# A change to a kernel

A Trainium2 kernel in raw Bass. Each change is traced through the code before it is run; then its result is given, and at the end why.

## The inputs

From the reference program:

~~~python
kernel_name = 'mk_gnn_preln_d2_gnn_r8_5cfd81'
~~~

The reference program's inputs, by name, type and shape:

~~~text
x: float32 [6250, 128]
src: int32 [206250]
dst: int32 [206250]
edge_attr_128: float32 [206250, 128]
edge_weight: float32 [206250]
L0_gnn_kernel: float32 [128, 128]
L0_gnn_bias: float32 [128]
L1_gnn_W_fwd: float32 [256, 128]
L1_gnn_b_fwd: float32 [128]
L1_gnn_W_back: float32 [256, 128]
L1_gnn_b_back: float32 [128]
L1_gnn_gamma: float32 [128]
L1_gnn_beta: float32 [128]
~~~

## The kernel

This version passes the check below. Parts that the changes do not touch are left out, as marked.

~~~python
from contextlib import ExitStack
import numpy as np
import concourse.bass as bass
from concourse import mybir
F32 = mybir.dt.float32
BF16 = mybir.dt.bfloat16
I16 = mybir.dt.int16
I32 = mybir.dt.int32
ALU = mybir.AluOpType
ACT = mybir.ActivationFunctionType
AX_X = mybir.AxisListType.X
N = 6250
E = 206250
F = 128
P = 128
NP, NT = 125, 50
J = 8
GE = P * J
NG = 2 * -(-E // (2 * GE))
EP = NG * GE
FULL = E // GE
EC = EP // P
ROWFULL, ROWTAIL = divmod(E, EC)
TAILP, TAILJ = divmod(E - FULL * GE, J)
PADKEY = N
SPARE = N + 1
ROWS = 6400
REC = 4
K = 4
LN_EPS = 1e-5
AGG_EPS = 1e-7
SLOPE = 0.01
WJ = 2 * J
SLOTS = 64
STEP = 4
NEAR = 16 * -(-(E // STEP + 1) // 16)
TILES = ROWS // P
HI = -(-N // P)
SUPER = TILES // 2
PAIRS = P
HH = 2 * HI
ROUND = 12582912.0
NODE_CUTS = (slice(0, 120), slice(120, NP))
EDGE_CUTS = (slice(0, 112), slice(112, ROWFULL))
def semaphores(nc, ctx, prefix):
    taken = []
    def sem(name):
        taken.append(nc.alloc_semaphore(prefix + name))
        return taken[-1]
    def clear():
        nc.clear_and_free_semaphores(taken)
        nc.all_engine_barrier()
    ctx.callback(clear)
    return sem
class Net:
    pass
def setup_and_degrees(nc, d):
    with ExitStack() as ctx:
        sb = lambda name, shape, dt=F32: ctx.enter_context(nc.sbuf_tensor(name, shape, dt))
        sem = semaphores(nc, ctx, "setup_")
        CUT = 10
# ... lines 62 to 67 left out
        rec = sb("rec", [P, NG, REC, J])
# ... lines 69 to 106 left out
        step = sem("step")
        stored = sem("stored")
        cleared = sem("cleared")
        AT, THEN = 20, 36
        SECTIONS = ((1, AT, "offsets"), (AT, THEN, "deviations"), (THEN, NG // 4, None))
        block = ctx.enter_context(nc.Block())
        @block.sync
        def _(sp):
# ... lines 115 to 139 left out
            sp.dma_start(groups(d.dst_offset), rel16[:]).then_inc(stored, 16)
            sp.dma_start(d.rec.rearrange("g p r -> p g r"), rec[:].rearrange("p g r j -> p g (r j)")).then_inc(stored, 16)
            sp.wait_ge(g_ready, 1)
            for cut in NODE_CUTS:
# ... lines 144 to 147 left out
        def _(pool):
            nc.gpsimd.memset(d.ident[:], 0.0).then_inc(ident_ready, 1)
            nc.gpsimd.memset(d.ones[:], 1.0).then_inc(iota_ready, 1)
            nc.gpsimd.iota(iota_i[:], pattern=[[1, P]], base=0, channel_multiplier=0).then_inc(iota_ready, 1)
            nc.gpsimd.iota(d.part_i[:], pattern=[[0, J]], base=0, channel_multiplier=1).then_inc(iota_ready, 1)
            pool.wait_ge(ident_ready, 1)
            nc.gpsimd.affine_select(out=d.ident[:], in_=d.ident[:], compare_op=ALU.not_equal, fill=1.0, base=0,
# ... lines 155 to 161 left out
        def _(act):
            act.wait_ge(x_in, 32)
            for t in range(NT):
                if t >= 2:
                    act.wait_ge(sums_ready, t - 1)
                nc.scalar.activation(scratch[:, t % 2, :], x[:, t, :], ACT.Copy, accum_out=stat[:, 0, t:t + 1]).then_inc(sums_ready, 1)
            act.wait_ge(mean_ready, 1)
            for t in range(NT):
                act.wait_ge(sums_ready, NT + t - 1)
                nc.scalar.activation(scratch[:, t % 2, :], x[:, t, :], ACT.Square, bias=stat[:, 0, t:t + 1], accum_out=stat[:, 1, t:t + 1]).then_inc(sums_ready, 1)
            act.wait_ge(var_ready, 1)
            nc.scalar.activation(stat[:, 2, :], stat[:, 1, :], ACT.Sqrt).then_inc(std_ready, 1)
# ... lines 174 to 179 left out
        def _(dve):
            count = [0]
            def link(ins):
                count[0] += 1
                ins.then_inc(done, 1)
                dve.wait_ge(done, count[0])
# ... lines 186 to 213 left out
            nc.vector.tensor_copy(w_parts[:, 2, :, :], twice(row_f[:]))
            nc.vector.tensor_copy(numbers[:], d.iota[:]).then_inc(parts_ready, 1)
            dve.wait_ge(parts_ready, 1)
            def offsets():
                dve.wait_ge(base_ready, 1)
                link(nc.vector.tensor_copy(base_b[:], spread[:, 0:NG]))
                nc.vector.tensor_copy(d.base_i[:], base_b[0:1, :])
                nc.vector.tensor_tensor(rel_f, dst_f, base_b[:].unsqueeze(2).to_broadcast([P, NG, J]), ALU.subtract).then_inc(rec_ready, 1)
                dve.wait_ge(rec_ready, 1)
                nc.vector.tensor_copy(rel16[:], rel_f).then_inc(rec_ready, 1)
# ... lines 224 to 228 left out
                dve.wait_ge(sums_ready, NT)
                nc.vector.tensor_scalar(stat[:, 0, :], stat[:, 0, :], -1.0 / F, None, ALU.mult).then_inc(mean_ready, 1)
            def deviations():
                dve.wait_ge(wide_summed, 1)
                nc.vector.tensor_scalar(d.windowed[:], spread[0:1, 256:257], 0.5, None, ALU.is_lt)
                dve.wait_ge(sums_ready, 2 * NT)
                nc.vector.tensor_scalar(stat[:, 1, :], stat[:, 1, :], 1.0 / F, LN_EPS, ALU.mult, ALU.add).then_inc(var_ready, 1)
                dve.wait_ge(std_ready, 1)
                link(nc.vector.reciprocal(stat[:, 1, :], stat[:, 2, :]))
                nc.vector.tensor_tensor(stat[:, 0, :], stat[:, 0, :], stat[:, 1, :], ALU.mult).then_inc(scale_ready, 1)
            def one_hots(i, h):
                n = 2 * i + h
                pair = lambda t, width: t[:, bass.ds(WJ * n, WJ), :].unsqueeze(2).to_broadcast([P, WJ, width // 2, 2])
                counted = lambda width: numbers[:, 0:width].rearrange("p (c two) -> p c two", two=2).unsqueeze(1).to_broadcast([P, WJ, width // 2, 2])
                for m, cols in enumerate((col_w[:, h, :, 3, :], col_hot[:, h, :, :])):
                    nc.vector.tensor_tensor(in_twos(cols), counted(NT), pair(col_of[:, m, :, :], NT), ALU.is_equal).then_inc(step, 1)
                    nc.vector.tensor_tensor(in_twos(row_hot[:, h, m, :, :]), counted(P), pair(row_of[:, m, :, :], P), ALU.is_equal)
                dve.wait_ge(step, 2 * n + 1)
                for part in range(3):
                    last = nc.vector.tensor_tensor(in_twos(col_w[:, h, :, part, :]), in_twos(col_w[:, h, :, 3, :]), pair(w_parts[:, part, :, :], NT), ALU.mult)
                last.then_inc(hot_ready, 1)
            one_hots(0, 0)
# ... lines 251 to 266 left out
            for part in range(3):
                link(nc.vector.tensor_tensor(deg[:], deg[:], hist[0:NP, part * NT:(part + 1) * NT], ALU.add))
            link(nc.vector.tensor_scalar(has_edge[:], deg[:], 0.0, None, ALU.is_gt))
            nc.vector.tensor_scalar(deg[:], deg[:], 1e-30, None, ALU.max).then_inc(var_ready, 1)
            dve.wait_ge(std_ready, 2)
            link(nc.vector.reciprocal(stat[:, 0, :], stat[:, 2, :]))
            link(nc.vector.tensor_tensor(d.dinv[:], stat[:, 0, :], has_edge[:], ALU.mult))
            dve.wait_ge(normed, NT)
            nc.vector.tensor_tensor(x[:], x[:], d.dinv[:].unsqueeze(2).to_broadcast([NP, NT, F]), ALU.mult).then_inc(g_ready, 1)
        @block.tensor
        def _(pe):
            def offsets():
                pe.wait_ge(rec_in, 16 * 3)
                pe.wait_ge(iota_ready, 3)
                nc.tensor.matmul(spread[:, 0:NG], d.ones[0:1, :], dst_f[0:1, :, 0], start=True, stop=True).then_inc(base_ready, 1)
                pe.wait_ge(wide_ready, 1)
                nc.tensor.matmul(spread[0:1, 256:257], wide[:, 2:3], d.ones[:, 0:1], start=True, stop=True).then_inc(wide_summed, 1)
            def chunks(i, h, first, last):
                pe.wait_ge(hot_ready, 2 * i + h + 1)
                for j in range(WJ):
                    ends = dict(start=first and j == 0, stop=last and j == WJ - 1)
                    nc.tensor.matmul(hist[:, 0:4 * NT], row_hot[:, h, 0, j, :], col_w[:, h, j, :, :].rearrange("p s n -> p (s n)"), **ends)
                    done_with = nc.tensor.matmul(hist_dst[:, 0:NT], row_hot[:, h, 1, j, :], col_hot[:, h, j, :], **ends)
                done_with.then_inc(hist_ready if last else hot_used, 1)
            chunks(0, 0, True, False)
            chunks(0, 1, False, False)
            for begin, end, then in SECTIONS:
                with pe.Fori(begin, end) as i:
                    chunks(i, 0, False, False)
                    chunks(i, 1, False, False)
                if then == "offsets":
                    offsets()
            chunks(NG // 4, 0, False, True)
def edge_pass(nc, d, name, rows_from, row_at, key_row, tables, weighted=False, attr=False, window_sums=False):
    width = tables[0].shape[1]
    windowed = row_at is None
    key_lin = (d.src_key, d.dst_key)[key_row]
    with ExitStack() as ctx:
        sb = lambda nm, shape, dt=F32: ctx.enter_context(nc.sbuf_tensor(f"{name}_{nm}", shape, dt))
        sem = semaphores(nc, ctx, name + "_")
        rec = sb("rec", [P, 2, REC, J])
        key_b = sb("key_b", [P, 2, P, J], I16)
        same = sb("same", [P, 2, J, P])
        earlier = sb("earlier", [P, J, P])
        before = sb("before", [P, J])
        to_f = sb("to_f", [P, J])
        to_i = sb("to_i", [P, 2, J], I32)
        pay = sb("pay", [P, 2, J, F])
        sums = sb("sums", [P, 2, J, width])
        if not windowed:
            at_i = sb("at_i", [P, 2, J], I32)
            rows = sb("rows", [P, 2, J, F])
        if attr:
            attrs = sb("attrs", [P, 2, J, F])
        if windowed:
            rel_b = sb("rel_b", [P, 2, P, J], BF16)
            window = sb("window", [P, 2, F])
            spread_hot = sb("spread_hot", [P, 2, J, P])
            sum_hot = sb("sum_hot", [P, 2, J, P])
        B = 4
        bank, row_bank, win_bank = d.bank[0:B], d.bank[4:6], d.bank[6:8]
        rec_in = [sem(f"rec_in{h}") for h in range(2)]
        key_in = [sem(f"key_in{h}") for h in range(2)]
        at_in = [sem(f"at_in{h}") for h in range(2)]
        attr_in = [sem(f"attr_in{h}") for h in range(2)]
        tail_in = sem("tail_in")
        rel_in = [sem(f"rel_in{h}") for h in range(2)]
        window_in = [sem(f"window_in{h}") for h in range(2)]
        rows_in = [[sem(f"rows_in{h}_{j}") for j in range(J)] for h in range(2)] if not windowed else None
        spread_ready, same_ready, sum_ready = sem("spread_ready"), sem("same_ready"), sem("sum_ready")
        step, to_ready = sem("step"), sem("to_ready")
        row_ready = sem("row_ready")
        paid = sem("paid")
        summed = sem("summed")
        group_done = sem("group_done")
        window_added = sem("window_added")
        staged = sem("staged")
        turns, load_turns = sem("turns"), sem("load_turns")
        added = [sem(f"added{k}") for k in range(K)]
        per_table = J // K
        LAST = NG // 2 - 1
        block = ctx.enter_context(nc.Block())
        def loop(eng, half):
            half(0, 0, True)
            half(0, 1, True)
            with eng.Fori(1, LAST) as i:
                half(i, 0, False)
                half(i, 1, False)
            half(LAST, 0, False)
            half(LAST, 1, False)
        def group_at(g):
            return slice(g * GE, (g + 1) * GE) if isinstance(g, int) else bass.ds(g * GE, GE)
        @block.sync
        def _(sp):
            def half(i, h, first):
                g = 2 * i + h
                if not first:
                    sp.wait_ge(to_ready, g - 1)
                    sp.sem_inc(load_turns, 1)
                    sp.wait_ge(paid, J * (g - 1))
                    sp.sem_inc(load_turns, 1)
                everywhere = lambda a: a[group_at(g)].rearrange("(o e) -> o e", o=1).to_broadcast([P, GE])
                flat = lambda t: t[:, h, :, :].rearrange("p q j -> p (q j)")
                sp.dma_start(rec[:, h, :, :].rearrange("p r j -> p (r j)"),
                             d.rec[bass.ds(g, 1), :, :].rearrange("o p r -> (o p) r")).then_inc(rec_in[h], 16)
                if windowed:
                    sp.dma_start(flat(rel_b), everywhere(d.dst_offset)).then_inc(rel_in[h], 16)
                sp.dma_start(flat(key_b), everywhere(key_lin)).then_inc(key_in[h], 16)
                if not first:
                    sp.wait_ge(group_done, g - 1)
                    sp.sem_inc(load_turns, 1)
                if windowed:
                    base = sp.value_load(d.base_i[0:1, bass.ds(g, 1)], min_val=0, max_val=N)
                    sp.dma_start(window[:, h, :], rows_from[bass.ds(base, P), :]).then_inc(window_in[h], 16)
                if not windowed:
                    sp.dma_start(at_i[:, h, :], row_at[group_at(g)].rearrange("(p j) -> p j", j=J)).then_inc(at_in[h], 16)
                if attr and not (isinstance(g, int) and g == FULL):
                    sp.dma_start(flat(attrs), d.edge_attr[group_at(g), :].rearrange("(p j) f -> p (j f)", j=J)).then_inc(attr_in[h], 16)
                if attr and isinstance(g, int) and g == FULL:
                    at = g * GE + TAILP * J
                    sp.dma_start(flat(attrs[0:TAILP]), d.edge_attr[g * GE:at, :].rearrange("(p j) f -> p (j f)", j=J)).then_inc(attr_in[h], 16)
                    sp.dma_start(attrs[TAILP:TAILP + 1, h, 0:TAILJ, :].rearrange("p j f -> p (j f)"),
                                 d.edge_attr[at:E, :].rearrange("(p j) f -> p (j f)", p=1)).then_inc(tail_in, 16)
            loop(sp, half)
        @block.gpsimd
        def _(pool):
            def gather(i, h, j, first):
# ... lines 394 to 399 left out
                        pool.wait_ge(group_done, g - 1)
                        pool.wait_ge(paid, J * (g - 1))
                    pool.sem_inc(turns, 1)
                nc.gpsimd.indirect_dma_start(
                    out=rows[:, h, j, :], out_offset=None, in_=rows_from,
                    in_offset=bass.IndirectOffsetOnAxis(ap=at_i[:, h, j:j + 1], axis=0)).then_inc(rows_in[h][j], 16)
            def scatter(i, h, j, first):
                g = 2 * i + h
                if j == 0:
                    pool.wait_ge(to_ready, g + 1)
                pool.wait_ge(staged, J * g + j + 1)
                if not (first and h == 0 and j < K):
                    pool.wait_ge(added[j % K], 16 * (per_table * g + j // K))
                pool.sem_inc(turns, 1)
                nc.gpsimd.indirect_dma_start(
                    out=tables[j % K], out_offset=bass.IndirectOffsetOnAxis(ap=to_i[:, h, j:j + 1], axis=0),
                    in_=sums[:, h, j, :], in_offset=None, compute_op=ALU.add).then_inc(added[j % K], 16)
            for j in range(J):
                gather(0, 0, j, True)
            for j in range(J):
                gather(0, 1, j, True)
                scatter(0, 0, j, True)
            with pool.Fori(1, NG // 2) as i:
                for j in range(J):
                    gather(i, 0, j, False)
                    scatter(i - 1, 1, j, False)
                for j in range(J):
                    gather(i, 1, j, False)
                    scatter(i, 0, j, False)
            for j in range(J):
                scatter(LAST, 1, j, False)
            for k in range(K):
                pool.wait_ge(added[k], 16 * per_table * NG)
        @block.vector
        def _(dve):
            def add_window(g, h):
                dve.wait_ge(group_done, g + 1)
                base = dve.value_load(d.base_i[0:1, bass.ds(g, 1)], min_val=0, max_val=N)
                if not isinstance(g, int) or g > 0:
                    dve.wait_ge(window_added, g)
                at = bass.ds(base, P)
                nc.vector.tensor_tensor(d.attr_sums[:, at], d.attr_sums[:, at], win_bank[h][:, 0:P], ALU.add).then_inc(window_added, 1)
            def half(i, h, first):
                g = 2 * i + h
                dve.wait_ge(rec_in[h], 16 * (i + 1))
                if not first:
                    dve.wait_ge(group_done, g - 1)
                per_edge = lambda r: rec[:, h, r, :].unsqueeze(2).to_broadcast([P, J, P])
                by_chunk = lambda t: t[:, h, :, :].rearrange("p q j -> p j q")
                if windowed:
                    dve.wait_ge(rel_in[h], 16 * (i + 1))
                    nc.vector.tensor_scalar(spread_hot[:, h, :, :], by_chunk(rel_b), d.part[:, 0:1], None, ALU.is_equal).then_inc(spread_ready, 1)
                dve.wait_ge(key_in[h], 16 * (i + 1))
                nc.vector.tensor_tensor(same[:, h, :, :], by_chunk(key_b), per_edge(key_row), ALU.is_equal).then_inc(same_ready, 1)
                if windowed:
                    nc.vector.tensor_tensor(sum_hot[:, h, :, :], d.iota[:].unsqueeze(1).to_broadcast([P, J, P]), per_edge(2),
                                            ALU.is_equal).then_inc(sum_ready, 1)
                dve.wait_ge(same_ready, g + 1)
                nc.vector.tensor_tensor(earlier[:], same[:, h, :, :], d.before_me[:].unsqueeze(1).to_broadcast([P, J, P]), ALU.mult).then_inc(step, 1)
                nc.vector.tensor_tensor(to_f[:], d.spare[:], rec[:, h, key_row, :], ALU.subtract)
                dve.wait_ge(step, 5 * g + 1)
                nc.vector.reduce_sum(before[:], earlier[:], AX_X).then_inc(step, 1)
                dve.wait_ge(step, 5 * g + 2)
                nc.vector.tensor_scalar(before[:], before[:], 0.0, None, ALU.is_gt).then_inc(step, 1)
                dve.wait_ge(step, 5 * g + 3)
                nc.vector.tensor_tensor(to_f[:], to_f[:], before[:], ALU.mult).then_inc(step, 1)
                dve.wait_ge(step, 5 * g + 4)
                nc.vector.tensor_tensor(to_f[:], to_f[:], rec[:, h, key_row, :], ALU.add).then_inc(step, 1)
                dve.wait_ge(step, 5 * g + 5)
                if not first:
                    for k in range(K):
                        dve.wait_ge(added[k], 16 * per_table * (g - 1))
                nc.vector.tensor_copy(to_i[:, h, :], to_f[:]).then_inc(to_ready, 1)
                dve.wait_ge(to_ready, g + 1)
                if windowed and not (first and h == 0):
                    add_window(g - 1, 1 - h)
            loop(dve, half)
            if windowed:
                add_window(NG - 1, 1)
        @block.tensor
        def _(pe):
            def half(i, h, first):
                g = 2 * i + h
                def spread(j):
                    if not windowed or j >= J:
                        return
                    if not (first and h == 0 and j < 2):
                        pe.wait_ge(paid, J * g + j - 1)
                    nc.tensor.matmul(row_bank[j % 2][:, 0:F], spread_hot[:, h, j, :], window[:, h, :], start=True, stop=True).then_inc(row_ready, 1)
                if windowed:
                    pe.wait_ge(spread_ready, g + 1)
                    pe.wait_ge(window_in[h], 16 * (i + 1))
                spread(0)
                spread(1)
                pe.wait_ge(same_ready, g + 1)
                if windowed:
                    pe.wait_ge(sum_ready, g + 1)
                    if not first:
                        pe.wait_ge(window_added, g - 1)
                if attr:
                    pe.wait_ge(attr_in[h], 16 * (i + 1))
                    if isinstance(i, int) and g == FULL:
                        pe.wait_ge(tail_in, 16)
                for j in range(J):
                    ends = dict(start=(j == 0), stop=(j == J - 1))
                    if window_sums:
                        nc.tensor.matmul(win_bank[h][:, 0:P], attrs[:, h, j, :], sum_hot[:, h, j, :], **ends)
                    pe.wait_ge(paid, J * g + j + 1)
                    if not (first and h == 0 and j < B):
                        pe.wait_ge(staged, J * g + j + 1 - B)
                    last = nc.tensor.matmul(bank[j % B][:, 0:F], same[:, h, j, :], pay[:, h, j, :], start=True, stop=True)
                    if attr:
                        last = nc.tensor.matmul(bank[j % B][:, F:2 * F], same[:, h, j, :], attrs[:, h, j, :], start=True, stop=True)
                    last.then_inc(summed, 1)
                    spread(j + 2)
                pe.wait_ge(summed, J * (g + 1))
                pe.sem_inc(group_done, 1)
            loop(pe, half)
        @block.scalar
        def _(act):
            def half(i, h, first):
                g = 2 * i + h
                def make_pay(j):
                    if j >= J:
                        return
                    if j == 0:
                        act.wait_ge(rec_in[h], 16 * (i + 1))
                        if not first:
                            act.wait_ge(group_done, g - 1)
                    if windowed:
                        act.wait_ge(row_ready, J * g + j + 1)
                        row = row_bank[j % 2][:, 0:F]
                    else:
                        act.wait_ge(rows_in[h][j], 16 * (i + 1))
                        row = rows[:, h, j, :]
                    if weighted:
                        nc.scalar.activation(pay[:, h, j, :], row, ACT.Copy, scale=rec[:, h, 3, j:j + 1]).then_inc(paid, 1)
                    else:
                        nc.scalar.copy(pay[:, h, j, :], row).then_inc(paid, 1)
                make_pay(0)
                for j in range(J):
                    make_pay(j + 1)
                    act.wait_ge(summed, J * g + j + 1)
                    if not first:
                        act.wait_ge(added[j % K], 16 * (per_table * (g - 2) + j // K + 1))
                    nc.scalar.copy(sums[:, h, j, :], bank[j % B][:, 0:width]).then_inc(staged, 1)
            loop(act, half)
def gcn_nodes(nc, d):
    with ExitStack() as ctx:
        sb = lambda name, shape, dt=F32: ctx.enter_context(nc.sbuf_tensor("n1_" + name, shape, dt))
        sem = semaphores(nc, ctx, "n1_")
        HT = NT // 2
        PB = 3
# ... lines 553 to 561 left out
        EC = E // NP
# ... lines 563 to 598 left out
        def _(sp):
            def load_part(n):
                r, k = divmod(n, K)
                if n >= PB:
                    sp.wait_ge(part_used, n - PB + 1)
                for cut in NODE_CUTS:
                    sp.dma_start(part[cut, n % PB, :, :], half(nodes(d.tab_gcn[k]), r)[cut, :, 0:F]).then_inc(part_in[n % PB], 16)
# ... lines 606 to 620 left out
            sp.dma_start(w[:], d.kernel).then_inc(w_in, 16)
            sp.dma_start(bias[:], d.bias.rearrange("(o f) -> o f", o=1).to_broadcast([NP, F])).then_inc(w_in, 16)
            for cut in NODE_CUTS:
                sp.dma_start(x[cut], nodes(d.x)[cut]).then_inc(x_in, 16)
# ... lines 625 to 638 left out
        def _(pool):
            pool.wait_ge(row_ready, 1)
            pool.sem_inc(turns, 1)
            for t in range(TILES):
                nc.gpsimd.indirect_dma_start(
                    out=near[:, t, :], out_offset=None, in_=d.near,
                    in_offset=bass.IndirectOffsetOnAxis(ap=near_row_i[:, t:t + 1], axis=0)).then_inc(near_in, 16)
        @block.vector
        def _(dve):
            count = [0]
            def link(ins):
                count[0] += 1
                ins.then_inc(done, 1)
                dve.wait_ge(done, count[0])
            def starts():
# ... lines 654 to 661 left out
                link(nc.vector.reduce_sum(tile_cnt[:], cnt_tp[:], AX_X))
                nc.vector.tensor_copy(tile_cnt_b[:], tile_cnt[:].to_broadcast([TILES, P])).then_inc(cnt_ready, 1)
                dve.wait_ge(cnt_turned, 1)
                nc.vector.tensor_copy(cnt_pt[:], cnt_turn).then_inc(cnt_copied, 1)
# ... lines 666 to 695 left out
            def add_up(r):
                dve.wait_ge(acc_in[r], 32)
                for n in range(r * K, (r + 1) * K):
                    dve.wait_ge(part_in[n % PB], 32 * (n // PB + 1))
                    nc.vector.tensor_tensor(half(acc, r), half(acc, r), part[:, n % PB, :, :], ALU.add).then_inc(part_used, 1)
                    dve.wait_ge(part_used, n + 1)
            def products(r):
                for t in range(r * HT, (r + 1) * HT):
                    dve.wait_ge(prod_ready, t + 1)
                    nc.vector.scalar_tensor_tensor(scaled[:, t % 2, :], prod[t % 2][0:NP, 0:F], d.dinv[:, t:t + 1], bias[:],
                                                   ALU.mult, ALU.add).then_inc(prod_used, 1)
                    dve.wait_ge(prod_used, t + 1)
                    nc.vector.scalar_tensor_tensor(x[:, t, :], scaled[:, t % 2, :], 0.0, x[:, t, :], ALU.max, ALU.add,
                                                   accum_out=stat[:, 0, t:t + 1]).then_inc(x1_ready, 1)
                dve.wait_ge(x1_ready, HT * (r + 1))
                here = slice(r * HT, (r + 1) * HT)
                nc.vector.tensor_scalar(stat[:, 0, here], stat[:, 0, here], -1.0 / F, None, ALU.mult).then_inc(mean_ready, 1)
            starts()
            add_up(0)
# ... lines 715 to 720 left out
            dve.wait_ge(squared, NT)
            nc.vector.tensor_scalar(stat[:, 1, :], stat[:, 1, :], 1.0 / F, LN_EPS, ALU.mult, ALU.add).then_inc(var_ready, 1)
            dve.wait_ge(std_ready, 1)
            link(nc.vector.reciprocal(stat[:, 1, :], stat[:, 2, :]))
            dve.wait_ge(mean_ready, 2)
            nc.vector.tensor_tensor(stat[:, 0, :], stat[:, 0, :], stat[:, 1, :], ALU.mult).then_inc(scale_ready, 1)
        @block.tensor
        def _(pe):
# ... lines 729 to 735 left out
            def turn(t):
                if t >= 2:
                    pe.wait_ge(accT_ready, t - 1)
                nc.tensor.transpose(turned_at(t), acc[:, t, :], d.ident[0:NP, 0:NP]).then_inc(turn_ready, 1)
            def tiles(r):
                pe.wait_ge(part_used, K * (r + 1))
                turn(r * HT)
                for t in range(r * HT, (r + 1) * HT):
                    if t + 1 < (r + 1) * HT:
                        turn(t + 1)
                    if t >= 2:
                        pe.wait_ge(prod_used, t - 1)
                    pe.wait_ge(accT_ready, t + 1)
                    nc.tensor.matmul(prod[t % 2][0:NP, 0:F], accT[:, t % 2, :], w[:], start=True, stop=True).then_inc(prod_ready, 1)
# ... lines 750 to 762 left out
        def _(act):
            def turns_of(r):
                for t in range(r * HT, (r + 1) * HT):
                    act.wait_ge(turn_ready, t + 1)
                    if t >= 2:
                        act.wait_ge(prod_ready, t - 1)
                    nc.scalar.copy(accT[:, t % 2, :], turned_at(t)).then_inc(accT_ready, 1)
            def square(r):
                act.wait_ge(mean_ready, r + 1)
                for t in range(r * HT, (r + 1) * HT):
                    if t >= 2:
                        act.wait_ge(squared, t - 1)
                    nc.scalar.activation(squares[:, t % 2, :], x[:, t, :], ACT.Square, bias=stat[:, 0, t:t + 1],
                                         accum_out=stat[:, 1, t:t + 1]).then_inc(squared, 1)
            turns_of(0)
            for n, (t0, t1) in enumerate(batches):
# ... lines 779 to 789 left out
def dense_sums(nc, d):
    with ExitStack() as ctx:
        sb = lambda nm, shape, dt=F32: ctx.enter_context(nc.sbuf_tensor("ds_" + nm, shape, dt))
        sem = semaphores(nc, ctx, "ds_")
        QN = WJ
        GOES = PAIRS // QN
        PB = 4
        BATCHES = PAIRS // PB
        PER_GO = QN // PB
        HB = 4
        BLOCKS = -(-HI // HB)
        CHUNK = 10
        CHUNKS = TILES // CHUNK
        POOL_CHUNKS = 2
# ... lines 804 to 815 left out
        B = len(pair_bank)
# ... lines 817 to 830 left out
        FIRST_GO = {1: 2, 2: 3, 4: 4, 5: 5, 6: 6, 8: 7}
        AHEAD_GO = {10: 0, 11: 1}
        wide = lambda b: min(HB, HI - b * HB)
        def cut_chunk(eng, ops, c, link):
            tiles = slice(c * CHUNK, (c + 1) * CHUNK)
            h1 = src_sums[:, c * CHUNK * F:(c + 1) * CHUNK * F].rearrange("p (t f) -> p t f", f=F)
            eng.wait_ge(h1_in[c], 16)
            link(ops.tensor_copy(parts[:, tiles, 0, :], h1))
            link(ops.tensor_tensor(h1, h1, parts[:, tiles, 0, :], ALU.subtract))
            link(ops.tensor_copy(parts[:, tiles, 1, :], h1))
            ops.tensor_tensor(parts[:, tiles, 2, :], h1, parts[:, tiles, 1, :], ALU.subtract).then_inc(parts_ready[c], 1)
            eng.wait_ge(parts_ready[c], 1)
            ops.memset(src_sums[:, c * CHUNK * F:(c + 1) * CHUNK * F], 0.0).then_inc(src_zeroed, 1)
        def loop(eng, pair_of_tiles, head=1, peeled=0):
            for i in range(head):
                pair_of_tiles(i, 0, i == 0, False)
                pair_of_tiles(i, 1, i == 0, False)
            last = SUPER // 2 - peeled
            with eng.Fori(head, last) as i:
                pair_of_tiles(i, 0, False, False)
                pair_of_tiles(i, 1, False, False)
            for i in range(last, SUPER // 2):
                pair_of_tiles(i, 0, False, False)
                pair_of_tiles(i, 1, False, False)
            pair_of_tiles(SUPER // 2, 0, False, True)
# ... lines 856 to 884 left out
            def link(ins):
                count[0] += 1
                ins.then_inc(cut, 1)
                pool.wait_ge(cut, count[0])
# ... lines 889 to 908 left out
        def _(dve):
            count = [0]
            def link(ins):
                count[0] += 1
                ins.then_inc(done, 1)
                dve.wait_ge(done, count[0])
            def one_hots(t, odd, go, first=False):
# ... lines 916 to 925 left out
                nc.vector.tensor_tensor(in_twos(lo_hot[:, go % 2, :, :]), counted(P), per_place(0, P), ALU.is_equal)
                nc.vector.tensor_tensor(in_twos(hi_hot[:, go % 2, :, :]), counted(HH), per_place(1, HH), ALU.is_equal).then_inc(hot_ready, 1)
            nc.vector.tensor_copy(ident_b[:], d.ident[:]).then_inc(ready, 1)
            link(nc.vector.tensor_copy(numbers[:], d.iota[:]))
# ... lines 930 to 953 left out
            def pairs(t, h, batch, first=False):
                go, at = divmod(batch, PER_GO)
                if at == 0:
                    pe.wait_ge(hot_ready, GOES * t + go + 1)
                if not (first and batch < B):
                    back = B if batch >= B else batch + BATCHES - max(n for n in range(BATCHES) if n % B == batch)
                    pe.wait_ge(pair_copied, BATCHES * t + batch - back + 1)
                for c in range(PB):
                    q = at * PB + c
                    last = nc.tensor.matmul(pair_bank[batch % B][:, c * HH:(c + 1) * HH], lo_hot[:, go % 2, q, :], hi_hot[:, go % 2, q, :],
                                            start=True, stop=True)
                last.then_inc(pair_ready, 1)
# ... lines 966 to 971 left out
                def turn(b):
                    if b >= BLOCKS:
                        return
                    u, v = BLOCKS * t + b, (BLOCKS * h + b) % 2
                    if not (first and h == 0 and b < 2):
                        pe.wait_ge(turn_copied, u - 1)
                    for half in range(2):
                        for k in range(wide(b)):
                            at = (half * HB + k) * P
                            ins = nc.tensor.transpose(turn_bank[v][:, at:at + P], counts[:, h, b * HB + k, half, :], ident_b[:])
                    ins.then_inc(turn_ready, 1)
# ... lines 983 to 1015 left out
            def keep_counts(t, h, batch, first=False):
                if batch == 0 and not first:
                    act.wait_ge(back_ready, BLOCKS * (t - 1))
                act.wait_ge(pair_ready, BATCHES * t + batch + 1)
                to = counts[:, h, :, :, :].rearrange("p t b q -> p (t b) q")[:, :, batch * PB:(batch + 1) * PB]
                nc.scalar.copy(to, pair_bank[batch % B][:, 0:PB * HH].rearrange("p (c k) -> p k c", c=PB)).then_inc(pair_copied, 1)
# ... lines 1022 to 1025 left out
                def keep_turned(b):
                    if b >= BLOCKS:
                        return
                    u, v = BLOCKS * t + b, (BLOCKS * h + b) % 2
                    act.wait_ge(turn_ready, u + 1)
                    if not (first and h == 0 and b < 2):
                        act.wait_ge(back_ready, u - 1)
                    n = wide(b) * P
                    nc.scalar.copy(turned[:, v, :, 0:n], turn_bank[v].rearrange("p (b q) -> p b q", b=2)[:, :, 0:n]).then_inc(turn_copied, 1)
# ... lines 1035 to 1045 left out
def clear_tables(nc, tables):
    with ExitStack() as ctx:
        sem = semaphores(nc, ctx, "clear_")
        zeroed, cleared = sem("zeroed"), sem("cleared")
        CUT = 5
        zeros = ctx.enter_context(nc.sbuf_tensor("clear_zeros", [P, ROWS // P // CUT * 2 * F], F32))
        block = ctx.enter_context(nc.Block())
        @block.gpsimd
        def _(pool):
            nc.gpsimd.memset(zeros[:], 0.0).then_inc(zeroed, 1)
        @block.sync
        def _(sp):
            sp.wait_ge(zeroed, 1)
            for t in tables:
                view = t.rearrange("(p q r) c -> p q (r c)", p=P, q=CUT)
                for q in range(CUT):
                    sp.dma_start(view[:, q, :], zeros[:, 0:view.shape[2]]).then_inc(cleared, 16)
            sp.wait_ge(cleared, 16 * CUT * len(tables))
def turn_tables(nc, d, name, tables, outs):
    with ExitStack() as ctx:
        sb = lambda nm, shape, dt=F32: ctx.enter_context(nc.sbuf_tensor(f"{name}_{nm}", shape, dt))
        sem = semaphores(nc, ctx, name + "_")
        M = len(outs)
# ... lines 1069 to 1077 left out
            def block_of_rows(b):
                at = bass.ds(b * P, P)
                for k in range(K):
                    sp.dma_start(part[:, k, :], tables[k][at, 0:M * F]).then_inc(loaded, 16)
                sp.wait_ge(folded, M * (b + 1))
                sp.sem_inc(store_turns, 1)
                for m, out in enumerate(outs):
                    sp.dma_start(out[:, at], stage[:, m, :]).then_inc(stored, 16)
# ... lines 1086 to 1090 left out
        def _(dve):
            with dve.Fori(0, ROWS // P) as b:
                dve.wait_ge(loaded, 16 * K * (b + 1))
                nc.vector.reduce_sum(total[:], part[:].rearrange("p k f -> p f k"), AX_X).then_inc(added, 1)
        @block.tensor
        def _(pe):
            with pe.Fori(0, ROWS // P) as b:
                pe.wait_ge(added, b + 1)
                for m in range(M):
                    last = nc.tensor.transpose(turn[m][:, 0:P], total[:, m * F:(m + 1) * F], d.ident[:])
                last.then_inc(turned, 1)
        @block.scalar
        def _(act):
            def keep(b, first):
                act.wait_ge(turned, b + 1)
                if not first:
                    act.wait_ge(stored, 16 * M * b)
                for m in range(M):
                    nc.scalar.copy(stage[:, m, :], turn[m][:, 0:P]).then_inc(folded, 1)
            keep(0, True)
            with act.Fori(1, ROWS // P) as b:
                keep(b, False)
def load_sums(nc, d):
    with ExitStack() as ctx:
        sem = semaphores(nc, ctx, "load_")
# ... lines 1116 to 1119 left out
        def _(sp):
            sp.dma_start(d.src_sums[:, 0:N], d.src_t[:, 0:N]).then_inc(loaded, 16)
            for h in range(2):
                sp.dma_start(d.src_attr_half(h), d.table_half(0, h)).then_inc(acc_in, 16)
            for k in range(1, K):
                for h in range(2):
                    if k >= 2:
                        sp.wait_ge(part_used, 2 * (k - 2) + h + 1)
                    sp.dma_start(d.part_half(h), d.table_half(k, h)).then_inc(part_in[h], 16)
            sp.wait_ge(part_used, 2 * (K - 1))
            sp.dma_start(d.attr_by_dst[:, 0:N], d.attr_t[:, 0:N]).then_inc(loaded, 16)
            sp.wait_ge(loaded, 32)
        @block.vector
        def _(dve):
            dve.wait_ge(acc_in, 32)
            for k in range(1, K):
                for h in range(2):
                    dve.wait_ge(part_in[h], 16 * k)
                    if k >= 2:
                        dve.wait_ge(part_used, 2 * (k - 2) + h + 1)
                    nc.vector.tensor_tensor(d.src_attr_half(h), d.src_attr_half(h), d.part_half(h), ALU.add).then_inc(part_used, 1)
def last_nodes(nc, d):
    with ExitStack() as ctx:
        sb = lambda name, shape, dt=F32: ctx.enter_context(nc.sbuf_tensor("n2_" + name, shape, dt))
        sem = semaphores(nc, ctx, "n2_")
# ... lines 1145 to 1157 left out
        B = len(prod)
        HT = NT // 2
        SKEW = HT + 4
# ... lines 1161 to 1171 left out
        def _(sp):
            for m, a in enumerate((d.w_back[F:2 * F, :], d.w_back[0:F, :], d.w_fwd[F:2 * F, :], d.w_fwd[0:F, :])):
                sp.dma_start(w[:, m, :], a).then_inc(w_in, 16)
            for m, a in enumerate((d.b_back, d.b_fwd, d.gamma, d.beta)):
                sp.dma_start(per_feature[:, m, :], a.rearrange("(o f) -> o f", o=1).to_broadcast([NP, F])).then_inc(w_in, 16)
            sp.dma_start(row_sums[:], d.row_t[:, 0:N]).then_inc(row_in, 16)
            for cut in NODE_CUTS:
# ... lines 1179 to 1187 left out
        def _(pool):
            pool.wait_ge(w_in, 16 * 8)
            pool.wait_ge(x1_in, 32)
            nc.gpsimd.tensor_tensor(x1[:], x1[:], per_feature[:, 3, :].unsqueeze(1).to_broadcast([NP, NT, F]), ALU.add).then_inc(beta_added, 1)
        @block.vector
        def _(dve):
            count = [0]
            def link(ins):
                count[0] += 1
                ins.then_inc(done, 1)
                dve.wait_ge(done, count[0])
# ... lines 1199 to 1201 left out
            def add_biases(t):
                dve.wait_ge(prod_ready, t + 1)
                nc.vector.scalar_tensor_tensor(biased[:, t % 2, :], per_feature[:, 0, :], d.cnt_src[:, t:t + 1], prod[t % B][0:NP, 0:F],
                                               ALU.mult, ALU.add).then_inc(prod_used, 1)
            for r in range(2):
                for t in range(r * HT, (r + 1) * HT):
                    add_biases(t)
                    dve.wait_ge(prod_used, t + 1)
                    nc.vector.scalar_tensor_tensor(agg[:, t, :], per_feature[:, 1, :], d.cnt_dst[:, t:t + 1], biased[:, t % 2, :],
                                                   ALU.mult, ALU.add).then_inc(agg_ready, 1)
                    dve.wait_ge(agg_ready, t + 1)
                    nc.vector.scalar_tensor_tensor(leaky[:, t % 2, :], agg[:, t, :], SLOPE, agg[:, t, :], ALU.mult, ALU.max).then_inc(leaky_ready, 1)
                    dve.wait_ge(leaky_ready, t + 1)
                    if t == 0:
                        dve.wait_ge(h1_in, 32)
                    nc.vector.scalar_tensor_tensor(agg[:, t, :], leaky[:, t % 2, :], per_count[:, t:t + 1], h1[:, t, :], ALU.mult, ALU.add,
                                                   accum_out=stat[:, 0, t:t + 1]).then_inc(sum_ready, 1)
                dve.wait_ge(sum_ready, HT * (r + 1))
                here = slice(r * HT, (r + 1) * HT)
                nc.vector.tensor_scalar(stat[:, 0, here], stat[:, 0, here], -1.0 / F, None, ALU.mult).then_inc(mean_ready, 1)
            dve.wait_ge(squared, NT)
            nc.vector.tensor_scalar(stat[:, 1, :], stat[:, 1, :], 1.0 / F, LN_EPS, ALU.mult, ALU.add).then_inc(var_ready, 1)
            dve.wait_ge(std_ready, 1)
            link(nc.vector.reciprocal(stat[:, 1, :], stat[:, 2, :]))
            dve.wait_ge(mean_ready, 2)
            nc.vector.tensor_tensor(stat[:, 0, :], stat[:, 0, :], stat[:, 1, :], ALU.mult).then_inc(scale_ready, 1)
            dve.wait_ge(beta_added, 1)
            dve.wait_ge(scale_ready, 1)
# ... lines 1230 to 1232 left out
            for n, r in enumerate((1, 0)):
                if r == 0:
                    dve.wait_ge(normed, HT)
                nc.vector.tensor_tensor(half(agg, r), half(agg, r), per_feature[:, 2, :].unsqueeze(1).to_broadcast([NP, HT, F]), ALU.mult).then_inc(scaled, 1)
                dve.wait_ge(scaled, n + 1)
                nc.vector.tensor_tensor(half(agg, r), half(agg, r), half(x1, r), ALU.add).then_inc(out_ready, 1)
        @block.tensor
        def _(pe):
            def turn(t):
                if t >= NT:
                    return
                if t >= 2:
                    pe.wait_ge(turn_copied, t - 1)
                nc.tensor.transpose(turned[t % 2][:, 0:NP], d.src_attr[:, t, :], d.ident[0:NP, 0:NP]).then_inc(turn_ready, 1)
# ... lines 1247 to 1261 left out
        def _(act):
            def square(t):
                act.wait_ge(mean_ready, t // HT + 1)
                if t >= 2:
                    act.wait_ge(squared, t - 1)
                nc.scalar.activation(squares[:, t % 2, :], agg[:, t, :], ACT.Square, bias=stat[:, 0, t:t + 1],
                                     accum_out=stat[:, 1, t:t + 1]).then_inc(squared, 1)
            for t in range(NT):
                act.wait_ge(turn_ready, t + 1)
# ... lines 1271 to 1282 left out
def program(nc, d):
    dram = lambda name, shape, dt=F32: nc.dram_tensor(name, shape, dt).ap()
# ... lines 1285 to 1288 left out
    d.rec = dram("edge_records", (NG, P, REC * J))
# ... lines 1290 to 1296 left out
    with ExitStack() as ctx:
        sb = lambda name, shape, dt=F32: ctx.enter_context(nc.sbuf_tensor(name, shape, dt))
# ... lines 1299 to 1303 left out
        d.iota = sb("iota", [P, P])
        d.part_i = sb("part_i", [P, J], I32)
        d.part = sb("part", [P, J])
        d.before_me = sb("before_me", [P, P])
# ... lines 1308 to 1313 left out
        d.bank = [ctx.enter_context(nc.psum_tensor(f"bank{b}", [P, 512], F32)) for b in range(8)]
        with nc.sbuf_tensor("attr_sums", [F, ROWS], F32) as d.attr_sums:
# ... lines 1316 to 1322 left out
        with ExitStack() as inner:
            wide = lambda name, shape: inner.enter_context(nc.sbuf_tensor(name, shape, F32))
# ... lines 1325 to 1327 left out
            HT = NT // 2
# ... lines 1329 to 1342 left out
INPUTS = {"x": "x", "src": "src", "dst": "dst", "edge_attr_128": "edge_attr", "edge_weight": "w", "L0_gnn_kernel": "kernel",
          "L0_gnn_bias": "bias", "L1_gnn_W_fwd": "w_fwd", "L1_gnn_b_fwd": "b_fwd", "L1_gnn_W_back": "w_back",
          "L1_gnn_b_back": "b_back", "L1_gnn_gamma": "gamma", "L1_gnn_beta": "beta"}
def kernel(**inputs):
# ... lines 1347 to 1351 left out
    for name, short in INPUTS.items():
        a = np.ascontiguousarray(inputs[name])
        arrays[f"in_{name}"] = a
        d.__dict__[short] = nc.dram_tensor(f"in_{name}", a.shape, mybir.dt.from_np(a.dtype), kind="ExternalInput").ap()
    d.out = nc.dram_tensor("out", (N, F), F32, kind="ExternalOutput").ap()
# ... lines 1357 to 1359 left out
~~~

## The check

Each version is built for the chip and then run in the instruction-level simulator with its race detector on. The run must end, and the outputs must be finite and agree with the reference within bounds. A version can fail by a data race, a semaphore race, a deadlock, NaN or inf, wrong values, a read of memory that it has not written, or a refusal by the build. The simulator fills memory that was never written with NaN and refuses most reads of bytes that still belong to an earlier tile.

## Change 1, to the kernel above

~~~diff
--- before.py
+++ after.py
@@ -323,8 +323,9 @@
             window = sb("window", [P, 2, F])
             spread_hot = sb("spread_hot", [P, 2, J, P])
             sum_hot = sb("sum_hot", [P, 2, J, P])
-        B = 4
+        B = 2
         bank, row_bank, win_bank = d.bank[0:B], d.bank[4:6], d.bank[6:8]
+        iota_ps, before_me_ps = d.bank[2][:, 0:P], d.bank[2][:, P:2 * P]
         rec_in = [sem(f"rec_in{h}") for h in range(2)]
         key_in = [sem(f"key_in{h}") for h in range(2)]
         at_in = [sem(f"at_in{h}") for h in range(2)]
@@ -334,7 +335,7 @@
         window_in = [sem(f"window_in{h}") for h in range(2)]
         rows_in = [[sem(f"rows_in{h}_{j}") for j in range(J)] for h in range(2)] if not windowed else None
         spread_ready, same_ready, sum_ready = sem("spread_ready"), sem("same_ready"), sem("sum_ready")
-        step, to_ready = sem("step"), sem("to_ready")
+        step, to_ready, consts = sem("step"), sem("to_ready"), sem("consts")
         row_ready = sem("row_ready")
         paid = sem("paid")
         summed = sem("summed")
@@ -439,6 +440,9 @@
                     dve.wait_ge(window_added, g)
                 at = bass.ds(base, P)
                 nc.vector.tensor_tensor(d.attr_sums[:, at], d.attr_sums[:, at], win_bank[h][:, 0:P], ALU.add).then_inc(window_added, 1)
+            nc.vector.tensor_copy(iota_ps, d.iota[:]).then_inc(consts, 1)
+            nc.vector.tensor_copy(before_me_ps, d.before_me[:]).then_inc(consts, 1)
+            dve.wait_ge(consts, 2)
             def half(i, h, first):
                 g = 2 * i + h
                 dve.wait_ge(rec_in[h], 16 * (i + 1))
@@ -450,22 +454,22 @@
                     dve.wait_ge(rel_in[h], 16 * (i + 1))
                     nc.vector.tensor_scalar(spread_hot[:, h, :, :], by_chunk(rel_b), d.part[:, 0:1], None, ALU.is_equal).then_inc(spread_ready, 1)
                 dve.wait_ge(key_in[h], 16 * (i + 1))
-                nc.vector.tensor_tensor(same[:, h, :, :], by_chunk(key_b), per_edge(key_row), ALU.is_equal).then_inc(same_ready, 1)
+                for j in range(J):
+                    last = nc.vector.tensor_scalar(same[:, h, j, :], key_b[:, h, :, j], rec[:, h, key_row, j:j + 1], None, ALU.is_equal)
+                last.then_inc(same_ready, 1)
                 if windowed:
-                    nc.vector.tensor_tensor(sum_hot[:, h, :, :], d.iota[:].unsqueeze(1).to_broadcast([P, J, P]), per_edge(2),
+                    nc.vector.tensor_tensor(sum_hot[:, h, :, :], iota_ps.unsqueeze(1).to_broadcast([P, J, P]), per_edge(2),
                                             ALU.is_equal).then_inc(sum_ready, 1)
-                dve.wait_ge(same_ready, g + 1)
-                nc.vector.tensor_tensor(earlier[:], same[:, h, :, :], d.before_me[:].unsqueeze(1).to_broadcast([P, J, P]), ALU.mult).then_inc(step, 1)
                 nc.vector.tensor_tensor(to_f[:], d.spare[:], rec[:, h, key_row, :], ALU.subtract)
-                dve.wait_ge(step, 5 * g + 1)
-                nc.vector.reduce_sum(before[:], earlier[:], AX_X).then_inc(step, 1)
-                dve.wait_ge(step, 5 * g + 2)
-                nc.vector.tensor_scalar(before[:], before[:], 0.0, None, ALU.is_gt).then_inc(step, 1)
-                dve.wait_ge(step, 5 * g + 3)
-                nc.vector.tensor_tensor(to_f[:], to_f[:], before[:], ALU.mult).then_inc(step, 1)
-                dve.wait_ge(step, 5 * g + 4)
+                for j in range(J):
+                    last = nc.vector.scalar_tensor_tensor(earlier[:, j, :], key_b[:, h, :, j], rec[:, h, key_row, j:j + 1], before_me_ps,
+                                                          ALU.is_equal, ALU.mult, accum_out=before[:, j:j + 1])
+                last.then_inc(step, 1)
+                dve.wait_ge(step, 3 * g + 1)
+                nc.vector.scalar_tensor_tensor(to_f[:], before[:], 0.0, to_f[:], ALU.is_gt, ALU.mult).then_inc(step, 1)
+                dve.wait_ge(step, 3 * g + 2)
                 nc.vector.tensor_tensor(to_f[:], to_f[:], rec[:, h, key_row, :], ALU.add).then_inc(step, 1)
-                dve.wait_ge(step, 5 * g + 5)
+                dve.wait_ge(step, 3 * g + 3)
                 if not first:
                     for k in range(K):
                         dve.wait_ge(added[k], 16 * per_table * (g - 1))
~~~

### Trace

1. The hunks, in order.
 a. `B = 4` becomes `B = 2`: `bank` is now `d.bank[0:2]`. `iota_ps` and `before_me_ps` name columns 0:128 and 128:256 of `d.bank[2]`.
 b. A new semaphore `consts`.
 c. Before `half`, the vector queue makes two copies into bank 2 and waits on `consts` at 2.
 d. `same` is built by eight `tensor_scalar` instructions instead of one `tensor_tensor`. Only the last increments `same_ready`.
 e. `sum_hot` reads `iota_ps` instead of `d.iota`.
 f. The vector queue's own wait on `same_ready` goes. `earlier` and `before` come from eight `scalar_tensor_tensor` instructions with `accum_out`. The `reduce_sum` and the separate `is_gt` go. `step` goes from 5 to 3 counts per group.

2. Does B = 2 let the tensor queue overwrite a bank still being read? At edge column j it waits `pe.wait_ge(staged, J * g + j + 1 - B)`, now 8g + j - 1. The bank j % 2 was last used by the product two places earlier, whose copy makes `staged` equal 8g + j - 1.
 - Group 0: j = 0 and 1 skip the wait, and j = 2 waits for 1.
 - Group 1: `first and h == 0` is false, so j = 0 waits for 7. That is column 6 of group 0, which used bank 0.
 - Last group, g = NG - 1, j = 7: it waits for 8g + 6, which is column 5 in bank 1.
 The count matches the reuse distance each time. The two matmuls per bank in the attribute pass write columns 0:128 and 128:256, and each is a complete group with `start=True, stop=True`, so a cleared written-bit does no harm.

3. Can the shorter ring close a cycle? The scalar queue runs `make_pay(0)`, then for each j `make_pay(j + 1)`, the wait on `summed` at 8g + j + 1, and the copy. The tensor queue at j needs `paid` 8g + j + 1 and `staged` 8g + j - 1.
 - j = 2: pay 2 is made in scalar trip 1, after copy 0, so `staged` 1 is already there.
 - Windowed pass, j = 2: pay 2 needs `row_ready` 3, from `spread(2)`, issued after matmul 0 and waiting for `paid` 1. That holds.
 - Group edge: group g, j = 0 needs `staged` 8g - 1, and the scalar queue finishes all 8g copies before it reaches pay 0 of g.
 Copies for a later group wait for `added` of group g - 2. On the pool queue `scatter` of g - 2 needs `to_ready` g - 1 and the copies of g - 2, not anything of g. The gather's leading lines are partly left out, but its visible waits are `group_done` g - 1 and `paid` 8(g - 1), both from group g - 2, whose scatter is placed earlier in the pool order. No cycle follows from the printed lines.

4. Who else touches bank 2? In this pass the tensor engine uses banks 0 and 1, `d.bank[4:6]` and `d.bank[6:8]`. The scalar engine reads banks 0, 1, 4 and 5. So only the vector engine touches bank 2. Data from an earlier phase is separated by the phase's block ending and by `nc.all_engine_barrier()` in `clear`. A pass writes its constants afresh before using them. The PSUM collision rule, which the Trainium skill states by bank and quadrant between two engines, is not met here.

5. Are the constants written before they are read? Both `tensor_copy` instructions increment `consts`, and `dve.wait_ge(consts, 2)` needs both before `half` issues anything. The only increments are these two and the only waiter is the vector queue. The sources `d.iota` and `d.before_me` are program-level [P, P] tensors, and `before_me` was read by the old version of every pass. `iota` is read in setup for `numbers`. The copied data is fp32 into PSUM, a 4-byte write, which is legal.

6. Are the new operands legal? `sum_hot` has one PSUM input (`iota_ps`, broadcast with step 0) and one SBUF input. Each of the eight accumulating `scalar_tensor_tensor` instructions has `key_b` in SBUF, a [P, 1] fp32 scalar in SBUF, and `before_me_ps` in PSUM. The Trainium skill's PSUM page allows VectorE at most one tensor input from PSUM, and each of these instructions has exactly one. All start at partition 0. `key_b[:, h, :, j]` is [P, P] with a 16-byte step and element-aligned. `add_biases` already gives the same instruction a PSUM `in1`. The int32 refusal for accumulator reads does not fit, as the output and accumulator are fp32 and the key is int16.

7. Is `same` complete for the tensor queue? Eight instructions write `same[:, h, j, :]` for j = 0 to 7, and the last increments `same_ready` to g + 1. The vector engine is strictly FIFO in the skill, and `one_hots` likewise increments only on its last of three. The values are `key_b[p, q, j] == rec[p, j]`, as before. Overwriting slot h is covered by `dve.wait_ge(group_done, g - 1)`, after group g - 2's matmuls. The dropped `same_ready` wait protected only the `earlier` product, which no longer reads `same`.

8. Does `key_b`, now read longer, get overwritten? The sync queue waits for `to_ready` g - 1 before loading slot h for group g. That increment comes from group g - 2's `to_i` copy, issued after waiting on `step` 3(g - 2) + 3, so its sixteen key reads are finished. The same wait covers the record reads on the vector queue.

9. Does the `step` chain hold? Increments per group: the eighth accumulating instruction, the masked product, the final add. Waits are 3g + 1, 3g + 2 and 3g + 3.
 - g = 0: 1, 2, 3.
 - g = 1: 4, 5, 6.
 - g = NG - 1: 3NG at the end.
 The unincremented `to_f` subtraction stands before the eight instructions, and the wait on 3g + 1 follows them on the FIFO engine. `before` is not rewritten until the next group, after 3g + 2 was waited for. `earlier` has no reader, and its next write follows that same chain. The `to_i` copy's read of `to_f` ends at `to_ready` g + 1, which is awaited.

10. Are the values right? `earlier[p, j, q] = (key_b[p, q, j] == rec[p, j]) * before_me[p, q]`, and `before[:, j]` should be its sum over q. The old reduction gave the same. If `accum_out` folded with the second ALU operation, here `mult`, the result would be a product and duplicates would be missed. The uses in `products` and `last_nodes` have `ALU.add` second, so they do not separate the two readings. The skill does not say which fold `scalar_tensor_tensor` uses; its accumulator entry for ScalarE adds. The instruction spends both its operations on elements, so a sum is the likelier reading, but this stays the least certain point. Then `(before > 0) * to_f + rec` selects the spare row or the key exactly as the two removed steps did.

11. Weighing. Ring, bank ownership, semaphore counts and operand placement all close on printed lines. The riskiest new access is the accumulating read of `before_me_ps`, ordered by `dve.wait_ge(consts, 2)` and consumed after `dve.wait_ge(step, 3 * g + 1)`. The remaining doubt is the accumulator's fold. The forecast is that the version passes.

Verdict before the run: it passes the check (chance of passing: 84 in 100).

### Result

The version passed the check. It also gave the right result on a Trainium2 chip.

## Why change 1 passed

A near version failed with a data race:

~~~text
PsumBankConflict: PSUM bank conflict (core 0): DVE READ(bank6) and the earlier PE WRITE(bank6) both use PSUM bank 6, partitions 0-31, and nothing orders them: the earlier instruction is PE instruction #3249 and engine DVE is only synchronized with PE instructions through #3234.
Prior Instruction I-2014 :  PE Matmult out=[dt.float32@bank6_set:[[512, 128], [1, 128]]] in=[dt.float32@gw_sum_hot_set+384:[[2048, 128], [1, 128]], dt.float32@gw_attrs_set+384:[[2048, 128], [1, 128]]] start_tensor_calc=False stop_tensor_calc=False tile_size=(128, 128) tile_position=(0, 0) 
[cut]
~~~

From that version to this one:

~~~diff
--- before.py
+++ after.py
@@ -324,7 +324,7 @@
             spread_hot = sb("spread_hot", [P, 2, J, P])
             sum_hot = sb("sum_hot", [P, 2, J, P])
-        B = 4
+        B = 2
         bank, row_bank, win_bank = d.bank[0:B], d.bank[4:6], d.bank[6:8]
-        iota_ps, before_me_ps = win_bank[0][:, P:2 * P], win_bank[1][:, P:2 * P]
+        iota_ps, before_me_ps = d.bank[2][:, 0:P], d.bank[2][:, P:2 * P]
         rec_in = [sem(f"rec_in{h}") for h in range(2)]
         key_in = [sem(f"key_in{h}") for h in range(2)]
~~~

The easiest place to break was the PSUM bank chosen for the two constants, because the vector queue reads them in every group while the tensor queue keeps writing its own banks. The line that keeps it right is `iota_ps, before_me_ps = d.bank[2][:, 0:P], d.bank[2][:, P:2 * P]`, made possible by `B = 2`, which takes `d.bank[2]` out of `bank`. With `row_bank` on `d.bank[4:6]` and `win_bank` on `d.bank[6:8]`, no other engine touches bank 2 during the pass.

The near version put the constants in columns `P:2 * P` of the `win_bank` banks. Its message names a DVE read and a PE write on bank 6. The PE output starts at the bank's start, with 128 columns, and its inputs are `gw_sum_hot_set` and `gw_attrs_set`, so it is the window-sum matmul into `win_bank[h][:, 0:P]`. The DVE read is cut off; it is likely the `sum_hot` build reading `iota_ps`, which lay in `win_bank[0]`. The columns are disjoint, but the PSUM page's rule is by bank and quadrant, not address. At the start of `half`, the vector queue's only wait on the tensor queue is for `group_done` g - 1, so the preceding group's matmuls may still run.

The trace in hindsight. Step 4 decided it: it listed every bank in use and found bank 2 touched by the vector engine alone. Step 2 covered the price of that, the shorter ring, and its counts hold on recount: the wait is 8g + j - 1, giving 1 at group 0, j = 2, and 7 at group 1, j = 0. The `step` counts in step 9 also hold, 3 per group. The pass settles the doubt in step 10: the accumulator of `scalar_tensor_tensor` gives `before` a usable count here, since the values agreed in the simulator and on the chip. Step 3 rested partly on the left-out lines of `gather`, and step 10 on a guess about the fold.

To carry over. When a change parks constants in PSUM for the vector engine, check that no other engine uses that whole bank in the same partitions while they are read; disjoint columns are not enough.
